# First layernorm's normalise step moved from VectorE to ScalarE, with its shift computed on GpSimd

A Trainium2 kernel in raw Bass, reviewed for correctness before it was run.

## The reference

~~~python
import numpy as np
import jax
import jax.numpy as jnp
def _softmax(x, axis=-1):
    return jax.nn.softmax(x, axis=axis)
def _gelu(x):
    return jax.nn.gelu(x, approximate=True)
def _silu(x):
    return jax.nn.silu(x)
def _sigmoid(x):
    return jax.nn.sigmoid(x)
def _layernorm(x, axis=-1, eps=1e-05):
    m = jnp.mean(x, axis=axis, keepdims=True)
    v = jnp.var(x, axis=axis, keepdims=True)
    return (x - m) / jnp.sqrt(v + eps)
def _scatter_add(tgt, idx, src, axis=0):
    return tgt.at[idx].add(src)
def _segment_sum(src, seg, n):
    return jax.ops.segment_sum(src, seg, n)
kernel_name = 'mk_seq_preln_d1_jaxref_r8_ceba30'
def setup_inputs(seed: int=0):
    np.random.seed(seed)
    _w = jnp.asarray
    def _L0_attn_setup():
        import jax, jax.numpy as jnp
        import numpy as np
        H = 16
        EPS_DEN = 1e-06
        def _decay_scan(x, decay, init):
            xT = jnp.moveaxis(x, 2, 0)
            def step(s, xt):
                s = decay * s + xt
                return (s, s)
            _, ys = jax.lax.scan(step, init, xT)
            return jnp.moveaxis(ys, 0, 2)
        def _phi(z):
            return jax.nn.elu(z) + 1.0
        def _reference_tuple_inner(x, w_qkv, w_out, decay_param):
            B, T, Hid = x.shape
            D = Hid // H
            qkv = x @ w_qkv
            q, k, v = jnp.split(qkv, 3, axis=-1)
            def to_bhtd(t):
                return t.reshape(B, T, H, D).transpose(0, 2, 1, 3)
            q = _phi(to_bhtd(q))
            k = _phi(to_bhtd(k))
            v = to_bhtd(v)
            decay = jax.nn.sigmoid(decay_param).reshape(1, H, 1)
            init = jnp.zeros((B, H, D), dtype=x.dtype)
            running_kv = _decay_scan(k * v, decay, init)
            running_ksum = _decay_scan(k, decay, init)
            den = jnp.clip(jnp.sum(q * running_ksum, axis=-1, keepdims=True), EPS_DEN, None)
            out = q * running_kv / den
            out = out.transpose(0, 2, 1, 3).reshape(B, T, Hid) @ w_out
            new_kv = running_kv[:, :, -1, :]
            new_ksum = running_ksum[:, :, -1, :]
            return (out, new_kv, new_ksum)
        key = jax.random.key(seed)
        k1, k2, k3 = jax.random.split(key, 3)
        x = jax.random.normal(k1, (2, 512, 256), dtype=jnp.float32)
        w_qkv = jax.random.normal(k2, (256, 768), dtype=jnp.float32) * 0.02
        w_out = jax.random.normal(k3, (256, 256), dtype=jnp.float32) * 0.02
        decay_param = jnp.full((H,), 0.95, dtype=jnp.float32)
        return {'x': x, 'w_qkv': w_qkv, 'w_out': w_out, 'decay_param': decay_param}
    _L0_attn_in = _L0_attn_setup()
    def _L0_ffn_setup():
        import jax, jax.numpy as jnp
        import numpy as np
        B, S, H = (1, 64, 256)
        I = 192
        E = 32
        K = 4
        SCALE = 1.8
        key = jax.random.key(seed)
        ks = jax.random.split(key, 9)
        init = lambda k, shape: jax.random.normal(k, shape, jnp.float32) * (1.0 / np.sqrt(shape[-1]))
        return {'x': jax.random.normal(ks[0], (B, S, H), jnp.float32), 'router_w': init(ks[1], (E, H)), 'router_b': jnp.zeros((E,), jnp.float32), 'gate_w': init(ks[2], (E, I, H)), 'up_w': init(ks[3], (E, I, H)), 'down_w': init(ks[4], (E, H, I)), 'shared_gate_w': init(ks[5], (I, H)), 'shared_up_w': init(ks[6], (I, H)), 'shared_down_w': init(ks[7], (H, I))}
    _L0_ffn_in = _L0_ffn_setup()
    _d = {'L0_attn_x': _L0_attn_in['x'], 'L0_attn_w_qkv': _L0_attn_in['w_qkv'], 'L0_attn_w_out': _L0_attn_in['w_out'], 'L0_attn_decay_param': _L0_attn_in['decay_param'], 'L0_ffn_router_w': _L0_ffn_in['router_w'], 'L0_ffn_router_b': _L0_ffn_in['router_b'], 'L0_ffn_gate_w': _L0_ffn_in['gate_w'], 'L0_ffn_up_w': _L0_ffn_in['up_w'], 'L0_ffn_down_w': _L0_ffn_in['down_w'], 'L0_ffn_shared_gate_w': _L0_ffn_in['shared_gate_w'], 'L0_ffn_shared_up_w': _L0_ffn_in['shared_up_w'], 'L0_ffn_shared_down_w': _L0_ffn_in['shared_down_w']}
    _x0 = _d['L0_attn_x']
    _d['L0_attn_x'] = jax.random.normal(jax.random.fold_in(jax.random.key(seed), 1), (8, 512, 256), dtype=_x0.dtype)
    del _x0
    return _d
def reference(L0_attn_x, L0_attn_w_qkv, L0_attn_w_out, L0_attn_decay_param, L0_ffn_router_w, L0_ffn_router_b, L0_ffn_gate_w, L0_ffn_up_w, L0_ffn_down_w, L0_ffn_shared_gate_w, L0_ffn_shared_up_w, L0_ffn_shared_down_w):
    def _L0_attn_ref(x, w_qkv, w_out, decay_param):
        import jax, jax.numpy as jnp
        import numpy as np
        H = 16
        EPS_DEN = 1e-06
        def _decay_scan(x, decay, init):
            xT = jnp.moveaxis(x, 2, 0)
            def step(s, xt):
                s = decay * s + xt
                return (s, s)
            _, ys = jax.lax.scan(step, init, xT)
            return jnp.moveaxis(ys, 0, 2)
        def _phi(z):
            return jax.nn.elu(z) + 1.0
        def _reference_tuple_inner(x, w_qkv, w_out, decay_param):
            B, T, Hid = x.shape
            D = Hid // H
            qkv = x @ w_qkv
            q, k, v = jnp.split(qkv, 3, axis=-1)
            def to_bhtd(t):
                return t.reshape(B, T, H, D).transpose(0, 2, 1, 3)
            q = _phi(to_bhtd(q))
            k = _phi(to_bhtd(k))
            v = to_bhtd(v)
            decay = jax.nn.sigmoid(decay_param).reshape(1, H, 1)
            init = jnp.zeros((B, H, D), dtype=x.dtype)
            running_kv = _decay_scan(k * v, decay, init)
            running_ksum = _decay_scan(k, decay, init)
            den = jnp.clip(jnp.sum(q * running_ksum, axis=-1, keepdims=True), EPS_DEN, None)
            out = q * running_kv / den
            out = out.transpose(0, 2, 1, 3).reshape(B, T, Hid) @ w_out
            new_kv = running_kv[:, :, -1, :]
            new_ksum = running_ksum[:, :, -1, :]
            return (out, new_kv, new_ksum)
        return _reference_tuple_inner(x, w_qkv, w_out, decay_param)[0]
    def _L0_ffn_ref(x, router_w, router_b, gate_w, up_w, down_w, shared_gate_w, shared_up_w, shared_down_w):
        import jax, jax.numpy as jnp
        import numpy as np
        B, S, H = (1, 64, 256)
        I = 192
        E = 32
        K = 4
        SCALE = 1.8
        b, s, h = x.shape
        xf = x.reshape(-1, h).astype(jnp.float32)
        logits = xf @ router_w.T + router_b
        top_vals, top_idx = jax.lax.top_k(logits, K)
        rw = jax.nn.softmax(top_vals, axis=-1) * SCALE
        combine = jnp.einsum('tke,tk->te', jax.nn.one_hot(top_idx, E, dtype=xf.dtype), rw)
        g = jax.nn.silu(jnp.einsum('th,eih->tei', xf, gate_w))
        u = jnp.einsum('th,eih->tei', xf, up_w)
        routed = jnp.einsum('tei,ehi,te->th', g * u, down_w, combine)
        sg = jax.nn.silu(xf @ shared_gate_w.T)
        su = xf @ shared_up_w.T
        shared = sg * su @ shared_down_w.T
        return (routed + shared).reshape(b, s, h)
    x = L0_attn_x
    x = x + _L0_attn_ref(_layernorm(x, axis=-1), L0_attn_w_qkv, L0_attn_w_out, L0_attn_decay_param)
    x = x + _L0_ffn_ref(_layernorm(x, axis=-1), L0_ffn_router_w, L0_ffn_router_b, L0_ffn_gate_w, L0_ffn_up_w, L0_ffn_down_w, L0_ffn_shared_gate_w, L0_ffn_shared_up_w, L0_ffn_shared_down_w)
    return x
_drawn_inputs = setup_inputs
def setup_inputs(seed=0):
    import zlib
    import numpy as np
    out = dict(_drawn_inputs(seed))
    spreads = {'L0_attn_decay_param': (0.949999988079071, 0.6), 'L0_ffn_router_b': (0.0, 0.1)}
    factors = {'L0_attn_w_qkv': 3.524, 'L0_attn_w_out': 3.43}
    for name, (base, spread) in spreads.items():
        noise = np.random.default_rng([zlib.crc32(name.encode()), seed]).standard_normal(out[name].shape)
        drawn = base * np.exp(spread * noise) if base else spread * noise
        out[name] = jnp.asarray(drawn.astype(out[name].dtype))
    for name, factor in factors.items():
        out[name] = (out[name] * factor).astype(out[name].dtype)
    return out
~~~

## The kernel before

This version passed the check below.

Parts that the change does not touch are left out, as marked.

~~~python
import concourse.bass as bass
from concourse import mybir
from contextlib import ExitStack
def moe_block(nc, x, w_qkv, w_out, decay_param, router_w, router_b, gate_w, up_w, down_w,
              shared_gate_w, shared_up_w, shared_down_w, out):
    f32, f16, i32, u32 = mybir.dt.float32, mybir.dt.float16, mybir.dt.int32, mybir.dt.uint32
    ALU = mybir.AluOpType
    ACT = mybir.ActivationFunctionType
    AX = mybir.AxisListType
    P = 128
    NB, S, H = x.shape
    T = NB * S
    NT = T // P
    TS = S // P
    HC = H // P
    HEADS = decay_param.shape[0]
    D = H // HEADS
    E, I, _ = gate_w.shape
    K = 4
    LN_EPS = 1e-5
    DEN_EPS = 1e-6
    IC = I - P
    GU = 2 * I
    GUW = HC * 2 * GU
    DNW = 4 * H
    EW = GUW + DNW
    NE = E + 1
    PREP = 3
    EARLY = PREP * NB
    ROUTED = T * K // P + E
    TILES = ROUTED + NT
    ROUND = 4
    SCALE = 1.8
    xv = x.rearrange("b (j p) h -> b p j h", p=P)
    ctx = ExitStack()
    with ctx:
        def sb(name, shape, dt):
            return ctx.enter_context(nc.sbuf_tensor(name, shape, dt))
        def ps(name, shape, dt=f32):
            return ctx.enter_context(nc.psum_tensor(name, shape, dt))
        def sem(name):
            return ctx.enter_context(nc.semaphore(name))
        xn2_dram = nc.dram_tensor("xn2_scratch", [T, 2 * H], f16, kind="Internal").ap()
        TERMS = K + 1
        y_dram = nc.dram_tensor("y_scratch", [T * TERMS + ROUTED * P, H], f32, kind="Internal").ap()
# ... lines 46 to 50 left out
        W = sb("W", [P, NE * EW], f16)
        LATE = (NE - EARLY) * EW // 2
        late = W[:, EARLY * EW:NE * EW].bitcast(f32)
        ARENA = 8960
# ... lines 55 to 60 left out
                assert at[0] <= size, (at[0], size)
                return region[:, a:at[0]]
            return carve
        carve = carver(late, LATE)
        xnT = carve(HC * S).rearrange("p (c t) -> p c t", c=HC)
        wqkv_sb = carve(HC * 3 * H).rearrange("p (c n) -> p c n", c=HC)
        wout_sb = carve(HC * H).rearrange("p (c n) -> p c n", c=HC)
        kv = [carve(S) for _ in range(HC)]
        kphi = [carve(S) for _ in range(HC)]
        qks = [carve(S) for _ in range(HC)]
        qphi = [carve(S) for _ in range(HC)]
        ksum = [carve(S) for _ in range(HC)]
        kvsum = [carve(S) for _ in range(HC)]
        attn_words = carve(HC * S)
        attnT = attn_words.rearrange("p (c t) -> p c t", c=HC)
        rden_rows = attn_words.rearrange("p (j h) -> p j h", j=TS)
        xn = carve(TS * H).rearrange("p (j h) -> p j h", j=TS)
        blockones_at = carve(P)
        rden = carve(TS * HEADS)
        carve = carver(arena, ARENA)
        gu_nat = carve(PREP * 3 * H).rearrange("p (e m h) -> p e m h", e=PREP, m=3)
        dn_nat = carve(PREP * HC * (I + IC)).rearrange("p (e c i) -> p e c i", e=PREP, c=HC)
        x_sb = [carve(TS * H).rearrange("p (j h) -> p j h", j=TS) for _ in range(2)]
        x1_sb = carve(TS * H).rearrange("p (j h) -> p j h", j=TS)
        xn2 = x1_sb
        xn2_split = carve(TS * H).bitcast(f16).rearrange("p (j s h) -> p j s h", j=TS, s=2)
        xT2 = [carve(H).bitcast(f16).rearrange("p (s c t) -> p s c t", s=2, c=HC) for _ in range(2)]
        STAGED = PREP * (3 * H + HC * (I + IC))
        carve = carver(arena[:, STAGED:], ARENA - STAGED)
        chosen = [carve(E * NT // 2).bitcast(f16) for _ in range(K)]
        dest = carve(E * NT)
        picked = carve(E * NT)
        wide = [carve(2 * H) for _ in range(2)]
        carve = carver(arena[:, STAGED:], K * E * NT // 2)
        lo_hot = [carve(K * P).rearrange("p (k s) -> p k s", k=K) for _ in range(2)]
        DVE_HOT = K - 1
        hi_hot = [carve(ROUTED) for _ in range(DVE_HOT)]
# ... lines 98 to 169 left out
        psG = [psK, psQ]
        psA = [psV, psT[2]]
        psY = [psD[:, 0, 0:H], psD[:, 1, 0:H]]
        consts_loaded = sem("consts_loaded")
        wattn_loaded = sem("wattn_loaded")
        x_loaded = [sem(f"x_loaded{n}") for n in range(2)]
        residual_loaded = sem("residual_loaded")
        wstage_loaded = sem("wstage_loaded")
        x1_stored = sem("x1_stored")
        xn2_stored = sem("xn2_stored")
        setup_pool = sem("setup_pool")
        consts_made = sem("consts_made")
        setup_mm = sem("setup_mm")
        setup_act = sem("setup_act")
        setup_dve = sem("setup_dve")
        ln_stats = [sem(f"ln_stats{n}") for n in range(2)]
        ln_aggr = [sem(f"ln_aggr{n}") for n in range(2)]
        ln_vare = [sem(f"ln_vare{n}") for n in range(2)]
        ln_rstd = [sem(f"ln_rstd{n}") for n in range(2)]
        xn_ready = sem("xn_ready")
        xn_transposed = sem("xn_transposed")
        xnT_ready = sem("xnT_ready")
        k_ready, q_ready, v_ready = sem("k_ready"), sem("q_ready"), sem("v_ready")
        k_acted, q_acted = sem("k_acted"), sem("q_acted")
        kphi_done, kv_done, ksum_done = sem("kphi_done"), sem("kv_done"), sem("ksum_done")
        qphi_done, kvsum_done = sem("qphi_done"), sem("kvsum_done")
        qks_done, qkv_done = sem("qks_done"), sem("qkv_done")
        den_ready = sem("den_ready")
        den_clipped, den_inverted = sem("den_clipped"), sem("den_inverted")
        rden_spread, rden_turned = sem("rden_spread"), sem("rden_turned")
        attn_done = sem("attn_done")
        proj_ready = sem("proj_ready")
        x1_done = sem("x1_done")
        xn2_ready = sem("xn2_ready")
        hi_done = sem("hi_done")
        split_done = sem("split_done")
        xn2_transposed = sem("xn2_transposed")
# ... lines 207 to 238 left out
        R_ROUNDS, S_ROUNDS = ROUTED // ROUND, NT // ROUND
        ALL_ROUNDS = R_ROUNDS + S_ROUNDS
# ... lines 241 to 257 left out
        class Step:
            def __init__(self, b, parity, half, before=True, now=True, after=True):
                self.b, self.parity, self.half = b, parity, half
                self.before, self.now, self.after = before, now, after
# ... lines 262 to 271 left out
        SLOTS = [("prep", n) for n in range(3)] + [("xn", c) for c in range(HC)] + [("prep", n) for n in range(3, 6)] \
# ... lines 273 to 284 left out
        def wait_bank(eng, kind, n, st):
# ... lines 286 to 292 left out
            elif slot % 3 < HC:
                eng.wait_ge(*evacuated("xn", slot % 3, -1))
        def load_experts(eng, which):
            routed = PREP if which is not None else E % PREP
            if which is None:
                which = bass.ds(E - routed, routed)
            for src, dst in ((gate_w[which, 0:P], gu_nat[:, 0:routed, 0]), (gate_w[which, P:I], gu_nat[0:IC, 0:routed, 1]),
                             (up_w[which, 0:P - IC], gu_nat[IC:P, 0:routed, 1]), (up_w[which, P - IC:I], gu_nat[:, 0:routed, 2])):
                eng.dma_start(dst, src.rearrange("e p h -> p e h")).then_inc(wstage_loaded, 16)
            for q in range(routed):
                eng.dma_start(dn_nat[:, q, :, 0:I], down_w[which][q:q + 1].rearrange("e (c p) i -> p (e c) i", p=P)).then_inc(wstage_loaded, 16)
            if routed < PREP:
                for src, dst in ((shared_gate_w[0:P], gu_nat[:, routed, 0]), (shared_gate_w[P:I], gu_nat[0:IC, routed, 1]),
                                 (shared_up_w[0:P - IC], gu_nat[IC:P, routed, 1]), (shared_up_w[P - IC:I], gu_nat[:, routed, 2])):
                    eng.dma_start(dst, src).then_inc(wstage_loaded, 16)
                eng.dma_start(dn_nat[:, routed, :, 0:I], shared_down_w.rearrange("(c p) i -> p c i", p=P)).then_inc(wstage_loaded, 16)
        WSTAGE = 16 * (4 + PREP)
        LATE_STEPS = range(NB + 1, -(-NE // PREP))
        LAST_WSTAGE = WSTAGE * LATE_STEPS[-1] + WSTAGE + 16 * 4
        def staged(b):
            return LAST_WSTAGE if isinstance(b, int) and b == LATE_STEPS[-1] else WSTAGE * b + WSTAGE
        WS = 256.0
        @block.sync
        def _(sp):
            def sp_round(i, kind):
# ... lines 318 to 347 left out
                if isinstance(i, int) and i == ALL_ROUNDS:
                    for c in range(ROUND):
                        sp.wait_ge(out_stored[c], 16 * S_ROUNDS)
            sp.dma_start(x_sb[0], xv[0]).then_inc(x_loaded[0], 16)
            sp.dma_start(wqkv_sb, w_qkv.rearrange("(c p) n -> p c n", p=P)).then_inc(wattn_loaded, 16)
            sp.dma_start(x_sb[1], xv[1]).then_inc(x_loaded[1], 16)
            load_experts(sp, bass.ds(0, PREP))
            def step(st):
# ... lines 356 to 382 left out
        def _(pool):
# ... lines 384 to 386 left out
            nc.gpsimd.memset(mhalf[:, :], -0.5).then_inc(consts_made, 1)
            nc.gpsimd.memset(zero[:, :], 0.0).then_inc(consts_made, 1)
            nc.gpsimd.memset(eps[:, :], LN_EPS).then_inc(consts_made, 1)
            pool.wait_ge(setup_pool, 2)
            nc.gpsimd.affine_select(out=ident32[:, :], in_=ident32[:, :], compare_op=ALU.not_equal, fill=1.0,
                                    base=0, pattern=[[-1, P]], channel_multiplier=1).then_inc(consts_made, 1)
            hv = headsel.rearrange("p (h d) -> p h d", d=D)
            nc.gpsimd.affine_select(out=hv, in_=hv, compare_op=ALU.not_equal, fill=1.0,
                                    base=0, pattern=[[-1, HEADS], [0, D]], channel_multiplier=1).then_inc(consts_made, 1)
            pool.wait_ge(consts_made, 6)
            nc.gpsimd.tensor_copy(ident16[:, :], ident32[:, :]).then_inc(consts_made, 1)
            nc.gpsimd.iota(iota_i[:, :], [[1, ROUTED]], base=0, channel_multiplier=0).then_inc(setup_pool, 1)
# ... lines 399 to 402 left out
            nc.gpsimd.iota(gtab[:, 0:K * NT], [[P, K * NT]], base=P, channel_multiplier=1).then_inc(setup_pool, 1)
            pool.wait_ge(setup_pool, 6)
            nc.gpsimd.tensor_copy(iota_e[:, :], iota_i[:, 0:E]).then_inc(route_made, 1)
            nc.gpsimd.tensor_copy(iota_s[:, :], iota_i[:, :]).then_inc(route_made, 1)
# ... lines 407 to 412 left out
            def hold(semaphore, value):
                if not isinstance(value, int):
                    value = pool.to_reg(value)
                    pool.wait_ge(route_made, 9)
                pool.wait_ge(semaphore, value)
            def pool_round(i, kind):
                for c in range(ROUND):
# ... lines 420 to 423 left out
                    if kind_of(t - ROUND, i, kind) == "routed":
                        hold(scur_done, t - ROUND + 1)
                        nc.gpsimd.indirect_dma_start(y_dram[:, :], bass.IndirectOffsetOnAxis(ap=scur[:, c:c + 1], axis=0), y_sb[c], None).then_inc(y_stored[c], 16)
                for c in range(ROUND):
                    t = ROUND * i + c
                    if kind_of(t - 1, i, kind) == "shared":
                        j, r = t - 1 - ROUTED, (c - 1) % ROUND
                        pool.wait_ge(terms_scaled, j + 1)
                        nc.gpsimd.tensor_tensor(terms[r][:, 1:3], terms[r][:, 1:3], terms[r][:, 3:5], ALU.add).then_inc(pairs_added, 1)
                        pool.wait_ge(pairs_added, j + 1)
                        nc.gpsimd.tensor_tensor(terms[r][:, 1], terms[r][:, 1], terms[r][:, 2], ALU.add).then_inc(terms_added, 1)
            def gather(c):
                nc.gpsimd.indirect_dma_start(xg[c], None, xn2_dram[:, :], bass.IndirectOffsetOnAxis(ap=gcur[:, c:c + 1], axis=0)).then_inc(xg_loaded[c], 16)
            def root(n, b):
                pool.wait_ge(ln_aggr[n], TS * b + TS)
                nc.gpsimd.tensor_tensor(vare[n][:, :], mv[n][:, :, 1], eps[:, :], ALU.add).then_inc(ln_vare[n], 1)
                pool.wait_ge(ln_vare[n], b + 1)
                nc.gpsimd.tensor_tensor(rstd[n][:, :], vare[n][:, :], mhalf[:, :], ALU.pow).then_inc(ln_rstd[n], 1)
            def double_tail(b):
                pool.wait_ge(wstage_loaded, staged(b))
                nc.gpsimd.tensor_tensor(dn_nat[:, :, :, I:I + IC], dn_nat[:, :, :, P:I],
                                        zero[:, :].unsqueeze(1).unsqueeze(1).to_broadcast([P, PREP, HC, IC]), ALU.add).then_inc(tail_doubled, 1)
            def k_sum_product(b, c):
                pool.wait_ge(qphi_done, HC * b + c + 1)
                pool.wait_ge(ksum_done, HC * b + c + 1)
                nc.gpsimd.tensor_tensor(qks[c], qphi[c], ksum[c], ALU.mult).then_inc(qks_done, 1)
            def kv_sum_product(b, c):
                pool.wait_ge(kvsum_done, HC * b + c + 1)
                nc.gpsimd.tensor_tensor(kvsum[c], qphi[c], kvsum[c], ALU.mult).then_inc(qkv_done, 1)
            def step(st):
                b = st.b
                if st.after:
                    root(0, b + 1)
                if st.now:
                    k_sum_product(b, 0)
                double_tail(b)
                if st.before:
# ... lines 461 to 463 left out
                if st.before:
                    pool.wait_ge(hi_done, b)
                    nc.gpsimd.tensor_tensor(xn2_split[:, :, 1], xn2, xn2_split[:, :, 0], ALU.subtract).then_inc(split_done, 1)
                if st.now:
                    k_sum_product(b, 1)
# ... lines 469 to 471 left out
            for b in LATE_STEPS:
                double_tail(b)
                for n in range(9):
                    m = 9 * b + n
                    hi, lo, width = w_halves(PREP * b + n // 3, n % 3)
                    pool.wait_ge(prep_hi, m + 1)
                    nc.gpsimd.tensor_tensor(lo, wide[m % 2][:, 0:width], hi, ALU.subtract).then_inc(prep_lo, 1)
            pool.wait_ge(xn2_stored, 16 * NB)
            pool.wait_ge(prep_transposed, 9 * (LATE_STEPS[-1] + 1))
            hold(gcur_done, 1)
            for c in range(ROUND):
# ... lines 483 to 485 left out
        def _(act):
            act.dma_start(decay_in[:, :], decay_param.rearrange("(h o) -> h o", o=1)).then_inc(consts_loaded, 16)
            act.dma_start(rb_row[:, :], router_b.rearrange("(o e) -> o e", o=1)).then_inc(consts_loaded, 16)
            act.dma_start(rw_nat, router_w).then_inc(consts_loaded, 16)
            act.dma_start(wout_sb, w_out.rearrange("(c p) n -> p c n", p=P)).then_inc(wattn_loaded, 16)
            act.wait_ge(setup_mm, 1)
            nc.scalar.activation(decay[:, :], psK[:, 0:HC], ACT.Exp, scale=-1.0).then_inc(setup_act, 1)
            nc.scalar.activation(blockones, psQ[:, 0:P], ACT.Copy).then_inc(setup_act, 1)
            nc.scalar.activation(rb[:, :], psV[:, 0:E], ACT.Copy).then_inc(setup_act, 1)
            nc.scalar.activation(rwT[:, :, 0, :], psD[:, 0, 0:HC * E].rearrange("p (c e) -> p c e", c=HC), ACT.Copy).then_inc(setup_act, 1)
            def act_round(i, kind):
                for c in range(ROUND):
                    t = ROUND * i + c
                    if kind_of(t, i, kind):
                        act.wait_ge(gu_ready, t + 1)
                        nc.scalar.activation(gate[c % 2], psG[c % 2][:, 0:I], ACT.Silu, scale=1 / WS).then_inc(silu_done, 1)
                    if kind_of(t - 1, i, kind):
                        u = (c - 1) % 2
                        act.wait_ge(a_turned, t)
                        nc.scalar.activation(aT_hi[u], psA[u][:, 0:P], ACT.Copy).then_inc(aT_hi_done, 1)
                        nc.scalar.activation(aT_tail[u][0:IC], psA[u][0:IC, P:2 * P], ACT.Copy).then_inc(aT_hi_done, 1)
                    if kind_of(t - 2, i, kind) == "routed":
                        u = c % 2
                        y = (c - 2) % ROUND
                        act.wait_ge(y_ready, t - 1)
                        if kind or t - 2 >= ROUND:
                            act.wait_ge(y_stored[y], 16 * (i if c >= 2 else i - 1))
                        nc.scalar.activation(y_sb[y], psY[u], ACT.Copy, scale=1 / WS).then_inc(y_done, 1)
                        nc.scalar.activation(scur[:, y:y + 1], stab[:, bass.ds(t - 2, 1)], ACT.Copy).then_inc(scur_done, 1)
                    if kind_of(t - 1, i, kind) == "shared":
                        j, r = t - 1 - ROUTED, (c - 1) % ROUND
                        act.wait_ge(terms_loaded[r], 16 * ((i if c >= 1 else i - 1) - R_ROUNDS + 1))
                        for k in range(1, K):
                            last = nc.scalar.activation(terms[r][:, k], terms[r][:, k], ACT.Copy, scale=share[:, bass.ds(j, 1), k])
                        last.then_inc(terms_scaled, 1)
            def xn_out(b):
                for c in range(HC):
                    act.wait_ge(xn_transposed, HC * b + c + 1)
                    nc.scalar.activation(xnT[:, c, :], bank_of("xn", c)[:, :], ACT.Copy).then_inc(xnT_ready, 1)
            def prep_out(b, n):
                act.wait_ge(prep_transposed, 9 * b + n + 1)
                dst, _, width = w_halves(PREP * b + n // 3, n % 3)
                nc.scalar.activation(dst, bank_of("prep", n)[:, 0:width], ACT.Copy, scale=WS).then_inc(prep_hi, 1)
            def k_parts(b, c):
                act.wait_ge(k_ready, HC * b + c + 1)
                nc.scalar.activation(kv[c], psK[:, :], ACT.Exp)
                nc.scalar.activation(kphi[c], psK[:, :], ACT.Relu).then_inc(k_acted, 1)
            def q_parts(b, c):
                act.wait_ge(q_ready, HC * b + c + 1)
                nc.scalar.activation(qks[c], psQ[:, :], ACT.Exp)
                nc.scalar.activation(qphi[c], psQ[:, :], ACT.Relu).then_inc(q_acted, 1)
            def step(st):
                b = st.b
                if st.before and st.after:
                    act.wait_ge(xn_ready, TS * b)
                    act.dma_start(x_sb[1 - st.parity], xv[bass.ds(b + 1, 1)].rearrange("o p j h -> p (o j) h")).then_inc(x_loaded[1 - st.parity], 16)
                if st.now:
                    k_parts(b, 0)
                if st.before:
                    act.wait_ge(den_inverted, b)
                    nc.scalar.activation(attn_words.rearrange("p (n d) -> p n d", d=D), rden[:, :].unsqueeze(2).to_broadcast([P, TS * HEADS, D]), ACT.Copy).then_inc(rden_spread, 1)
                if st.now:
                    q_parts(b, 0)
                    k_parts(b, 1)
                prep_out(b, 0)
                if st.now:
                    q_parts(b, 1)
                prep_out(b, 1)
                if st.before:
                    act.wait_ge(xn2_ready, TS * b)
                    if not st.now:
                        act.wait_ge(xn2_stored, 16 * (b - 1))
                    nc.scalar.activation(xn2_split[:, :, 0], xn2, ACT.Copy).then_inc(hi_done, 1)
                prep_out(b, 2)
                if st.after:
                    xn_out(b + 1)
                prep_out(b, 3)
                prep_out(b, 4)
                prep_out(b, 5)
                if st.before:
                    for j in range(TS):
                        act.wait_ge(xn2_transposed, TS * (b - 1) + j + 1)
                        nc.scalar.activation(xT2[j % 2].rearrange("p s c t -> p (s c t)"),
                                             bank_of("xn2", j)[:, 0:H].bitcast(f16), ACT.Copy).then_inc(xT2_ready, 1)
                for n in range(6, 9):
                    prep_out(b, n)
            xn_out(0)
            steps(act, step)
            act.wait_ge(share_shifted, 1)
            nc.scalar.activation(share[:, :, :], share[:, :, :], ACT.Exp).then_inc(share_exp, 1)
            def late_out(b, n):
                m = 9 * b + n
                hi, _, width = w_halves(PREP * b + n // 3, n % 3)
                act.wait_ge(prep_transposed, m + 1)
                if m >= 9 * LATE_STEPS[0] + 2:
                    act.wait_ge(prep_lo, m - 1)
                nc.scalar.activation(wide[m % 2][:, 0:width], psT[n % 3][:, 0:width], ACT.Copy, scale=WS)
                nc.scalar.activation(hi, psT[n % 3][:, 0:width], ACT.Copy, scale=WS).then_inc(prep_hi, 1)
            def hot(j, parity):
                k = K - 1
                if not (isinstance(j, int) and j < 2):
                    act.wait_ge(placed, K * j - K)
                nc.scalar.activation(last_hi_hot[parity], iota_s[:, :], ACT.Abs, bias=minus_hi[:, k, bass.ds(j, 1)]).then_inc(distances, 1)
                act.wait_ge(distances, j + 1)
                nc.scalar.activation(last_hi_hot[parity], last_hi_hot[parity], ACT.Relu, bias=number[:, bass.ds(K * j + k, 1)],
                                     scale=minus_number[:, bass.ds(K * j + k, 1)]).then_inc(act_hot_done, 1)
            for n in range(9):
                late_out(LATE_STEPS[0], n)
            act.wait_ge(slots_ready, 2)
            hot(0, 0)
            for n in range(9):
# ... lines 597 to 603 left out
        def _(dve):
            def norm_stats(n, src, b):
                for j in range(TS):
                    nc.vector.bn_stats(stats[n][:, j], src[:, j]).then_inc(ln_stats[n], 1)
                wait_apart(dve, ln_stats[n], TS * b + TS)
                for j in range(TS):
                    nc.vector.bn_aggr(mv[n][:, j], stats[n][:, j]).then_inc(ln_aggr[n], 1)
            dve.wait_ge(x_loaded[0], 16)
            norm_stats(0, x_sb[0], 0)
            dve.wait_ge(setup_act, 4)
            nc.vector.tensor_scalar(decay[:, :], decay[:, :], 1.0, None, ALU.add).then_inc(setup_dve, 1)
            nc.vector.tensor_tensor(rwT[:, :, 1, :], psD[:, 0, 0:HC * E].rearrange("p (c e) -> p c e", c=HC),
                                    rwT[:, :, 0, :], ALU.subtract).then_inc(setup_dve, 1)
            dve.wait_ge(setup_dve, 2)
            nc.vector.memset(logits[:, :, :], 0.0).then_inc(logits_done, 1)
            nc.vector.reciprocal(decay[:, :], decay[:, :]).then_inc(setup_dve, 1)
            dve.wait_ge(setup_dve, 3)
            def norm(n, dst, src, b, done):
                dve.wait_ge(ln_rstd[n], b + 1)
                for j in range(TS):
                    nc.vector.tensor_scalar(dst[:, j], src[:, j], mv[n][:, j, 0:1], rstd[n][:, j:j + 1],
                                            ALU.subtract, ALU.mult).then_inc(done, 1)
            def phi(b, c):
                n = HC * b + c
# ... lines 628 to 631 left out
                dve.wait_ge(kphi_done, n + 1)
                nc.vector.tensor_tensor_scan(ksum[c], decay[:, c:c + 1].to_broadcast([P, S]), kphi[c], 0.0, ALU.mult, ALU.add).then_inc(ksum_done, 1)
            def k_times_v(b, c):
                dve.wait_ge(v_ready, HC * b + c + 1)
                if not (isinstance(b, int) and b == 0):
                    dve.wait_ge(attn_done, HC * b)
                nc.vector.tensor_tensor(kv[c], psV[:, :], kphi[c], ALU.mult).then_inc(kv_done, 1)
            def kv_sum(b, c):
                dve.wait_ge(kv_done, HC * b + c + 1)
                nc.vector.tensor_tensor_scan(kvsum[c], decay[:, c:c + 1].to_broadcast([P, S]), kv[c], 0.0, ALU.mult, ALU.add).then_inc(kvsum_done, 1)
            def prep_out(b, n):
                dve.wait_ge(prep_hi, 9 * b + n + 1)
                hi, dst, width = w_halves(PREP * b + n // 3, n % 3)
                nc.vector.scalar_tensor_tensor(dst, bank_of("prep", n)[:, 0:width], WS, hi, ALU.mult, ALU.subtract).then_inc(prep_lo, 1)
            def step(st):
                b = st.b
# ... lines 648 to 652 left out
                if st.after:
                    dve.wait_ge(x_loaded[1 - st.parity], 16 * ((st.half if st.parity == 0 else st.half + 1) + 1))
                    norm_stats(0, x_sb[1 - st.parity], b + 1)
                if st.before:
                    for c in range(HC):
                        if c == 0:
                            dve.wait_ge(rden_turned, b)
                            dve.wait_ge(qkv_done, HC * b)
                        nc.vector.tensor_tensor(attnT[:, c, :], kvsum[c], psD[:, c, :], ALU.mult).then_inc(attn_done, 1)
                if st.now:
                    phi(b, 0)
                    k_times_v(b, 0)
                if st.before:
                    for h in range(2):
                        if h == 0:
                            dve.wait_ge(residual_loaded, 16 * b)
                        dve.wait_ge(proj_ready, 2 * (b - 1) + h + 1)
                        nc.vector.tensor_tensor(x1_sb[:, 2 * h:2 * h + 2], psD[:, h, :].rearrange("p (j h) -> p j h", h=H),
                                                x1_sb[:, 2 * h:2 * h + 2], ALU.add).then_inc(x1_done, 1)
                    dve.wait_ge(x1_done, 2 * b)
                    norm_stats(1, x1_sb, b - 1)
                if st.after:
                    dve.wait_ge(xn_transposed, HC * b + HC)
                    norm(0, xn, x_sb[1 - st.parity], b + 1, xn_ready)
                if st.now:
                    kv_sum(b, 0)
                prep_out(b, 0)
                if st.before:
                    dve.wait_ge(x1_stored, 16 * b)
                    norm(1, xn2, x1_sb, b - 1, xn2_ready)
                for n in range(1, 6):
                    prep_out(b, n)
                if st.now:
                    phi(b, 1)
                    k_times_v(b, 1)
                    kv_sum(b, 1)
                if st.before:
                    dve.wait_ge(logits_ready, TS * b)
                    nc.vector.tensor_tensor(logits[:, :, :], psD[:, 0, 0:TS * E].rearrange("p (j e) -> p j e", e=E),
                                            rb[:, :].unsqueeze(1).to_broadcast([P, TS, E]), ALU.add).then_inc(logits_done, 1)
                for n in range(6, 9):
                    prep_out(b, n)
# ... lines 695 to 709 left out
            def dispatch():
# ... lines 711 to 715 left out
                link(v.tensor_copy(share_sum[:, :], topv[:, :, 0]))
                v.tensor_tensor(share[:, :, :], topv[:, :, :], share_sum[:, :].unsqueeze(2).to_broadcast([P, NT, K]), ALU.subtract).then_inc(share_shifted, 1)
                for k in range(K):
                    v.tensor_tensor(chosen[k].rearrange("p (e j) -> p e j", e=E), topi[:, :, k].unsqueeze(1).to_broadcast([P, E, NT]),
                                    iota_e[:, :].unsqueeze(2).to_broadcast([P, E, NT]), ALU.is_equal).then_inc(chosen_done, 1)
                dve.wait_ge(ranks_ready, 1)
                link(v.tensor_tensor_scan(dest, one[:, :].to_broadcast([P, E * NT]), psD[:, :, :].rearrange("p a b -> p (a b)"), 0.0, ALU.mult, ALU.add))
# ... lines 723 to 745 left out
                link(v.scalar_tensor_tensor(lo, hi, -float(P), flat, ALU.mult, ALU.add))
                v.tensor_scalar(rest[:, 0:K * NT], hi, -1.0, None, ALU.mult).then_inc(slots_ready, 1)
                v.tensor_scalar(minus_number, number[:, :], -1.0, None, ALU.mult).then_inc(slots_ready, 1)
                for n in range(2):
                    v.tensor_scalar((counts, shift)[n][:, :], tile_end[:, :], row[:, n:n + 1], None, ALU.is_le, ALU.add, accum_out=owner[:, n:n + 1]).then_inc(owner_done, 1)
                dve.wait_ge(owner_turned, 1)
                v.memset(owner_i[:, 0:2], 0)
                v.tensor_scalar(owner_i[:, 2:], psD[0:1, 0, 0:ROUTED], float(E - 1), float(EW), ALU.min, ALU.mult).then_inc(owner_ready, 1)
                def hot(j, parity, first):
                    col = bass.ds(j, 1)
                    if not first:
# ... lines 757 to 759 left out
                    for k in range(DVE_HOT):
                        n = K * j + k
                        if not (first and j == 0):
                            dve.wait_ge(placed, n - K + 1)
                        v.tensor_scalar(hi_hot[k], iota_s[:, :], slot_hi[:, k, col], number[:, bass.ds(n, 1)], ALU.is_equal, ALU.mult).then_inc(hot_done, 1)
                hot(0, 0, True)
                hot(1, 1, True)
# ... lines 767 to 788 left out
                link(v.reciprocal(share_sum[:, :], share_sum[:, :]))
                v.scalar_tensor_tensor(share[:, :, :], share[:, :, :], SCALE, share_sum[:, :].unsqueeze(2).to_broadcast([P, NT, K]), ALU.mult, ALU.mult).then_inc(share_done, 1)
                dve.wait_ge(share_done, 1)
            def turn_out(tile, c, kind):
# ... lines 793 to 796 left out
            def dve_round(i, kind):
                if isinstance(i, int) and i == 0:
                    turn_out(0, 0, None)
                for c in range(ROUND):
# ... lines 801 to 803 left out
                    if kind_of(t - 2, i, kind) == "shared":
                        j, r = t - 2 - ROUTED, (c - 2) % ROUND
                        dve.wait_ge(terms_added, j + 1)
                        nc.vector.scalar_tensor_tensor(terms[r][:, 0], terms[r][:, 0], share[:, bass.ds(j, 1), 0], terms[r][:, 1], ALU.mult, ALU.add).then_inc(o_started, 1)
                    if kind_of(t, i, kind):
                        dve.wait_ge(silu_done, t + 1)
                        nc.vector.scalar_tensor_tensor(act32[c % 2], psG[c % 2][:, I:GU], 1 / WS, gate[c % 2], ALU.mult, ALU.mult).then_inc(a_done, 1)
                    if kind_of(t - 1, i, kind):
                        u = (c - 1) % 2
                        dve.wait_ge(aT_hi_done, 2 * t)
                        nc.vector.tensor_tensor(aT_lo[u], psA[u][:, 0:P], aT_hi[u], ALU.subtract)
                        nc.vector.tensor_tensor(aT_tail[u][IC:P], psA[u][0:IC, P:2 * P], aT_tail[u][0:IC], ALU.subtract).then_inc(aT_lo_done, 1)
                    if kind_of(t - 2, i, kind) == "shared":
                        j, r = t - 2 - ROUTED, (c - 2) % ROUND
                        if kind or j >= ROUND:
                            dve.wait_ge(out_stored[r], 16 * ((i if c >= 2 else i - 1) - R_ROUNDS))
                        dve.wait_ge(o_started, j + 1)
                        dve.wait_ge(y_ready, t - 1)
                        nc.vector.scalar_tensor_tensor(o_sb[r], psY[c % 2], 1 / WS, terms[r][:, 0], ALU.mult, ALU.add).then_inc(o_done, 1)
            norm(0, xn, x_sb[0], 0, xn_ready)
            steps(dve, step)
            dispatch()
            rounds(dve, dve_round)
        @block.tensor
        def _(pe):
            pe.wait_ge(consts_made, 7)
            pe.wait_ge(consts_loaded, 48)
            for c in range(HC):
                nc.tensor.matmul(psK[:, c:c + 1], headsel[:, c * P:(c + 1) * P], decay_in[:, :], start=True, stop=True)
            nc.tensor.matmul(psQ[:, 0:P], headsel[:, 0:P], headsel[:, 0:P], start=True, stop=True)
            nc.tensor.matmul(psV[:, 0:E], ones_row, rb_row[:, :], start=True, stop=True)
            for c in range(HC):
                last = nc.tensor.transpose(psD[:, 0, c * E:(c + 1) * E], rw_nat[:, c * P:(c + 1) * P], ident32[0:E, 0:E])
            last.then_inc(setup_mm, 1)
            def xn_in(b):
                pe.wait_ge(xn_ready, TS * b + TS)
                for c in range(HC):
                    for j in range(TS):
                        last = nc.tensor.transpose(bank_of("xn", c)[:, j * P:(j + 1) * P], xn[:, j, c * P:(c + 1) * P], ident32[:, :])
                    last.then_inc(xn_transposed, 1)
            def prep_in(st, n, late=False):
                if n == 0:
# ... lines 846 to 862 left out
            def late_and_dispatch():
# ... lines 864 to 878 left out
                last.then_inc(owner_turned, 1)
                def hot(j, parity, first=False, last=False):
                    for k in range(K):
                        if k < DVE_HOT:
                            pe.wait_ge(hot_done, DVE_HOT * j + k + 1)
                        else:
                            pe.wait_ge(act_hot_done, j + 1)
                        nc.tensor.matmul(psV[:, 0:ROUTED], lo_hot[parity][:, k], hi_hot[k] if k < DVE_HOT else last_hi_hot[parity], start=(first and k == 0), stop=(last and k == K - 1)).then_inc(placed, 1)
                hot(0, 0, first=True)
                assert len(LATE_STEPS) == 2
# ... lines 889 to 1034 left out
_INS = ['L0_attn_x', 'L0_attn_w_qkv', 'L0_attn_w_out', 'L0_attn_decay_param', 'L0_ffn_router_w', 'L0_ffn_router_b',
        'L0_ffn_gate_w', 'L0_ffn_up_w', 'L0_ffn_down_w', 'L0_ffn_shared_gate_w', 'L0_ffn_shared_up_w', 'L0_ffn_shared_down_w']
_OUTS = [((8, 512, 256), 'float32')]
def kernel(**inputs):
# ... lines 1039 to 1044 left out
    for name in _INS:
        a = _np.ascontiguousarray(inputs[name])
        arrays[f"in_{name}_dram"] = a
        args.append(nc.dram_tensor(f"in_{name}_dram", a.shape, _mybir.dt.from_np(a.dtype), kind="ExternalInput").ap())
    for i, (shape, dtype) in enumerate(_OUTS):
        dt = _mybir.dt.from_np(_np.dtype(dtype))
        args.append(nc.dram_tensor(f"out_{i}_dram", shape, dt, kind="ExternalOutput").ap())
# ... lines 1052 to 1056 left out
~~~

## The change

The change takes the elementwise part of the first layernorm off VectorE. GpSimd's `root` now also forms `ln_shift = -mean * rstd`, and ScalarE writes `xn` as `Identity(rstd * x + ln_shift)` with per-partition scale and bias. VectorE keeps only the statistics, so its time in each step goes to the scans, products and weight preparation. Two new semaphores serve this: `shift_made` orders GpSimd's in-place subtract after its multiply, and `shift_ready` hands the shift from GpSimd to ScalarE.

~~~diff
--- before.py
+++ after.py
@@ -75,8 +75,9 @@
         attnT = attn_words.rearrange("p (c t) -> p c t", c=HC)
         rden_rows = attn_words.rearrange("p (j h) -> p j h", j=TS)
         xn = carve(TS * H).rearrange("p (j h) -> p j h", j=TS)
         blockones_at = carve(P)
+        ln_shift = carve(TS)
         rden = carve(TS * HEADS)
         carve = carver(arena, ARENA)
         gu_nat = carve(PREP * 3 * H).rearrange("p (e m h) -> p e m h", e=PREP, m=3)
         dn_nat = carve(PREP * HC * (I + IC)).rearrange("p (e c i) -> p e c i", e=PREP, c=HC)
@@ -184,8 +185,9 @@
         setup_dve = sem("setup_dve")
         ln_stats = [sem(f"ln_stats{n}") for n in range(2)]
         ln_aggr = [sem(f"ln_aggr{n}") for n in range(2)]
         ln_vare = [sem(f"ln_vare{n}") for n in range(2)]
+        shift_made, shift_ready = sem("shift_made"), sem("shift_ready")
         ln_rstd = [sem(f"ln_rstd{n}") for n in range(2)]
         xn_ready = sem("xn_ready")
         xn_transposed = sem("xn_transposed")
         xnT_ready = sem("xnT_ready")
@@ -438,8 +440,13 @@
                 pool.wait_ge(ln_aggr[n], TS * b + TS)
                 nc.gpsimd.tensor_tensor(vare[n][:, :], mv[n][:, :, 1], eps[:, :], ALU.add).then_inc(ln_vare[n], 1)
                 pool.wait_ge(ln_vare[n], b + 1)
                 nc.gpsimd.tensor_tensor(rstd[n][:, :], vare[n][:, :], mhalf[:, :], ALU.pow).then_inc(ln_rstd[n], 1)
+                if n == 0:
+                    pool.wait_ge(ln_rstd[n], b + 1)
+                    nc.gpsimd.tensor_tensor(ln_shift, mv[n][:, :, 0], rstd[n][:, :], ALU.mult).then_inc(shift_made, 1)
+                    pool.wait_ge(shift_made, b + 1)
+                    nc.gpsimd.tensor_tensor(ln_shift, zero[:, :].to_broadcast([P, TS]), ln_shift, ALU.subtract).then_inc(shift_ready, 1)
             def double_tail(b):
                 pool.wait_ge(wstage_loaded, staged(b))
                 nc.gpsimd.tensor_tensor(dn_nat[:, :, :, I:I + IC], dn_nat[:, :, :, P:I],
                                         zero[:, :].unsqueeze(1).unsqueeze(1).to_broadcast([P, PREP, HC, IC]), ALU.add).then_inc(tail_doubled, 1)
@@ -525,8 +532,12 @@
             def prep_out(b, n):
                 act.wait_ge(prep_transposed, 9 * b + n + 1)
                 dst, _, width = w_halves(PREP * b + n // 3, n % 3)
                 nc.scalar.activation(dst, bank_of("prep", n)[:, 0:width], ACT.Copy, scale=WS).then_inc(prep_hi, 1)
+            def first_norm(b, src):
+                act.wait_ge(shift_ready, b + 1)
+                for j in range(TS):
+                    nc.scalar.activation(xn[:, j], src[:, j], ACT.Identity, scale=rstd[0][:, j:j + 1], bias=ln_shift[:, j:j + 1]).then_inc(xn_ready, 1)
             def k_parts(b, c):
                 act.wait_ge(k_ready, HC * b + c + 1)
                 nc.scalar.activation(kv[c], psK[:, :], ACT.Exp)
                 nc.scalar.activation(kphi[c], psK[:, :], ACT.Relu).then_inc(k_acted, 1)
@@ -546,8 +557,11 @@
                     nc.scalar.activation(attn_words.rearrange("p (n d) -> p n d", d=D), rden[:, :].unsqueeze(2).to_broadcast([P, TS * HEADS, D]), ACT.Copy).then_inc(rden_spread, 1)
                 if st.now:
                     q_parts(b, 0)
                     k_parts(b, 1)
+                if st.after:
+                    act.wait_ge(xn_transposed, HC * b + HC)
+                    first_norm(b + 1, x_sb[1 - st.parity])
                 prep_out(b, 0)
                 if st.now:
                     q_parts(b, 1)
                 prep_out(b, 1)
@@ -568,8 +582,9 @@
                         nc.scalar.activation(xT2[j % 2].rearrange("p s c t -> p (s c t)"),
                                              bank_of("xn2", j)[:, 0:H].bitcast(f16), ACT.Copy).then_inc(xT2_ready, 1)
                 for n in range(6, 9):
                     prep_out(b, n)
+            first_norm(0, x_sb[0])
             xn_out(0)
             steps(act, step)
             act.wait_ge(share_shifted, 1)
             nc.scalar.activation(share[:, :, :], share[:, :, :], ACT.Exp).then_inc(share_exp, 1)
@@ -670,11 +685,8 @@
                         nc.vector.tensor_tensor(x1_sb[:, 2 * h:2 * h + 2], psD[:, h, :].rearrange("p (j h) -> p j h", h=H),
                                                 x1_sb[:, 2 * h:2 * h + 2], ALU.add).then_inc(x1_done, 1)
                     dve.wait_ge(x1_done, 2 * b)
                     norm_stats(1, x1_sb, b - 1)
-                if st.after:
-                    dve.wait_ge(xn_transposed, HC * b + HC)
-                    norm(0, xn, x_sb[1 - st.parity], b + 1, xn_ready)
                 if st.now:
                     kv_sum(b, 0)
                 prep_out(b, 0)
                 if st.before:
@@ -819,9 +831,8 @@
                             dve.wait_ge(out_stored[r], 16 * ((i if c >= 2 else i - 1) - R_ROUNDS))
                         dve.wait_ge(o_started, j + 1)
                         dve.wait_ge(y_ready, t - 1)
                         nc.vector.scalar_tensor_tensor(o_sb[r], psY[c % 2], 1 / WS, terms[r][:, 0], ALU.mult, ALU.add).then_inc(o_done, 1)
-            norm(0, xn, x_sb[0], 0, xn_ready)
             steps(dve, step)
             dispatch()
             rounds(dve, dve_round)
         @block.tensor
~~~

## The check

The check is the build for the chip, then a run in the instruction-level simulator with its race detector on. The run must end, and the outputs must be finite and agree with the reference within bounds. The ways it can end:

A. it passes
B. a data race: two accesses to the same memory (SBUF, PSUM or DRAM) that nothing orders, a PSUM bank conflict among them
C. a semaphore race: a wait that different increments can meet, or an increment or clear that is not ordered with a wait and can change what the wait sees
D. deadlock or hang: instructions wait on each other for ever, whether the build finds the cycle, the simulator stops, or the run times out
E. NaN or inf turns up in an output or on the way
F. wrong values: finite, but they differ from the reference by more than the check allows
G. a read of memory that was never written or still holds another tile's data, or an access out of bounds
H. the build refuses the kernel: no space, an operand or instruction that the hardware rules do not allow, or a check of the builder such as low-precision accumulation
I. the chip stops the program with an error

## The review, before the run

**Space.** `LATE` is (33 − 24) · 2560 / 2 = 11520 words. The carve reaches 11392 after `blockones_at`, 11396 after `ln_shift` and 11460 after `rden`, so it fits. `ln_shift` lies in expert 32's weights, which are written only in late step 10. ScalarE's own `hi` write there follows its last read of `ln_shift`, and GpSimd's `lo` waits for `prep_hi`. Safe.

**Shift chain.** The multiply waits for `ln_rstd[n] >= b + 1`, the in-place subtract for `shift_made >= b + 1`, and ScalarE for `shift_ready >= b + 1`. Each semaphore gets one increment per batch from one engine, so the counts match.

**`xn`.** `xn_ready` still gets TS = 4 increments per batch, now all from ScalarE. Overwriting waits for `act.wait_ge(xn_transposed, HC * b + HC)`, as the old VectorE code did. Safe.

**`x_sb`.** The reload in step b waits for `xn_ready >= TS * b`, so batch b−1's norm has read that buffer. VectorE's statistics reads precede that norm through `ln_aggr` and `shift_ready`. Safe.

**Deadlock.** In step b, ScalarE waits on GpSimd's `root(0, b + 1)`, the first thing in GpSimd's step. That waits on VectorE's `norm_stats`, which stands early in VectorE's step and reads an x load that has already been issued, by SyncE for step 0 and by ScalarE for later steps. No cycle is visible.

**Operands and numerics.** Pointer scale and pointer bias are both already used in this kernel. `x*rstd - mean*rstd` in fp32 costs only rounding.

**Reuse of `mv[0]`, `rstd[0]` and `ln_shift`.** Each has a single copy, rewritten for every batch. Before the change, VectorE ran `norm(0, ...)` itself. Its `dve.wait_ge(ln_rstd[n], b + 1)` proved that GpSimd had read the variance in `mv[0]`. The wait on `ln_stats` inside the next `norm_stats` then kept its `bn_aggr` behind VectorE's own reads of `mv[0]` and `rstd[0]`. Both calls are now gone from VectorE, so another edge must replace them.

- *Step b ≥ 1.* In step b−1 ScalarE runs `first_norm(b)` before `prep_out(b-1, 0)`. VectorE's `prep_out` waits for `prep_hi`, 9(b−1)+1 through 9(b−1)+9, before it reaches step b. ScalarE is in order, so `norm_stats(0, ..., b + 1)` comes after `first_norm(b)` and after the GpSimd reads behind `shift_ready`. Ordered.

- *Step 0.* VectorE computes batch 0's statistics, waits for `setup_act >= 4` and `setup_dve >= 3`, and enters `steps(dve, step)`. The `setup_act` increments precede `first_norm(0)` on ScalarE. The hidden lines at the top of `step` probably hold the denominator clip and reciprocal under `st.before`, which is false here. The next wait is `x_loaded[1] >= 16`, met by a SyncE load that waited for nothing. `norm_stats(0, x_sb[1], 1)` then runs, and its `bn_aggr` overwrites `mv[0]`.

Nothing orders that write after GpSimd's batch-0 reads in `root(0, 0)`. Those are the variance read `mv[n][:, :, 1]` and the new mean read `mv[n][:, :, 0]`. GpSimd waits for `ln_aggr[0] >= 4`, which orders its reads only after the first write.

The same hole reaches ScalarE. GpSimd's `root(0, 1)` starts at `ln_aggr[0] >= 8`, an event from VectorE alone. It rewrites `rstd[0]` and `ln_shift` while `first_norm(0)` may still be in its four activations. `shift_ready` orders GpSimd to ScalarE, and no edge returns in step 0. Engines synchronise only through semaphores, as the Trainium skill's "Trainium Architecture — The Big Picture" states.

**Least trusted place.** The boundary between the VectorE prologue and step 0, where `norm(0, xn, x_sb[0], 0, xn_ready)` was removed. A wait on VectorE there for batch 0's norm, such as `xn_ready >= TS`, before the second `norm_stats(0, ...)` would order both. Only an undisplayed wait could close this. If the detector missed it, batch 0 could be normalised with batch 1's statistics.

A 6%, B 86%, C 2%, D 2%, E 0.5%, F 2%, G 0.5%, H 1%, I 0%.

Forecast: B

## The result

The version failed with a data race.

~~~text
RaceCondition: Single-core race (core 0)
WRITE(mv0) without proper synchronization with prior op READ(mv0) which is Pool instruction #28, but this WRITE is only synchronized with Pool instructions through #14.
Prior Instruction I-474 :  PL TensorTensor wait:S[ln_aggr0]>=4 out=[dt.float32@vare0_set:[[4, 128], [1, 4]]] in=[dt.float32@mv0_set+1:[[8, 128], [2, 4]], dt.float32@eps_set:[[4, 128], [1, 4]]] op=AluOpType.add  update:S[ln_vare0]++1
Current Instruction I-2088 : DVE BNStatsAggregate out=[dt.float32@mv0_set:[[8, 128], [1, 2]]] in=[dt.float32@stats0_set:[[24, 128], [1, 6]]]  update:S[ln_aggr0]++1
~~~

## The repair

A later version passed the same check. Against the failing version:

~~~diff
--- before.py
+++ after.py
@@ -434,18 +434,20 @@
                         nc.gpsimd.tensor_tensor(terms[r][:, 1:3], terms[r][:, 1:3], terms[r][:, 3:5], ALU.add).then_inc(pairs_added, 1)
                         pool.wait_ge(pairs_added, j + 1)
                         nc.gpsimd.tensor_tensor(terms[r][:, 1], terms[r][:, 1], terms[r][:, 2], ALU.add).then_inc(terms_added, 1)
             def gather(c):
                 nc.gpsimd.indirect_dma_start(xg[c], None, xn2_dram[:, :], bass.IndirectOffsetOnAxis(ap=gcur[:, c:c + 1], axis=0)).then_inc(xg_loaded[c], 16)
             def root(n, b):
                 pool.wait_ge(ln_aggr[n], TS * b + TS)
                 nc.gpsimd.tensor_tensor(vare[n][:, :], mv[n][:, :, 1], eps[:, :], ALU.add).then_inc(ln_vare[n], 1)
                 pool.wait_ge(ln_vare[n], b + 1)
+                if n == 0 and not (isinstance(b, int) and b == 0):
+                    pool.wait_ge(xn_ready, TS * b)
                 nc.gpsimd.tensor_tensor(rstd[n][:, :], vare[n][:, :], mhalf[:, :], ALU.pow).then_inc(ln_rstd[n], 1)
                 if n == 0:
                     pool.wait_ge(ln_rstd[n], b + 1)
                     nc.gpsimd.tensor_tensor(ln_shift, mv[n][:, :, 0], rstd[n][:, :], ALU.mult).then_inc(shift_made, 1)
                     pool.wait_ge(shift_made, b + 1)
                     nc.gpsimd.tensor_tensor(ln_shift, zero[:, :].to_broadcast([P, TS]), ln_shift, ALU.subtract).then_inc(shift_ready, 1)
             def double_tail(b):
                 pool.wait_ge(wstage_loaded, staged(b))
                 nc.gpsimd.tensor_tensor(dn_nat[:, :, :, I:I + IC], dn_nat[:, :, :, P:I],
@@ -614,18 +616,20 @@
             with act.Fori(5, NT // 2) as i:
                 hot(2 * i, 0)
                 hot(2 * i + 1, 1)
             rounds(act, act_round)
         @block.vector
         def _(dve):
             def norm_stats(n, src, b):
                 for j in range(TS):
                     nc.vector.bn_stats(stats[n][:, j], src[:, j]).then_inc(ln_stats[n], 1)
+                if n == 0 and not (isinstance(b, int) and b == 0):
+                    dve.wait_ge(shift_ready, b)
                 wait_apart(dve, ln_stats[n], TS * b + TS)
                 for j in range(TS):
                     nc.vector.bn_aggr(mv[n][:, j], stats[n][:, j]).then_inc(ln_aggr[n], 1)
             dve.wait_ge(x_loaded[0], 16)
             norm_stats(0, x_sb[0], 0)
             dve.wait_ge(setup_act, 4)
             nc.vector.tensor_scalar(decay[:, :], decay[:, :], 1.0, None, ALU.add).then_inc(setup_dve, 1)
             nc.vector.tensor_tensor(rwT[:, :, 1, :], psD[:, 0, 0:HC * E].rearrange("p (c e) -> p c e", c=HC),
                                     rwT[:, :, 0, :], ALU.subtract).then_inc(setup_dve, 1)
~~~

## Which parts matter

Each of these was run through the same check:

- only the part of the repair at lines 443 to 443 (from `nc.gpsimd.tensor_tensor(rstd[n][:, :], vare[n][:, :], mhalf[:, :], ALU`) of the failing version: failed with a data race, as before
- only the part of the repair at lines 623 to 623 (from `wait_apart(dve, ln_stats[n], TS * b + TS)`) of the failing version: failed with a data race ("RaceCondition: Single-core race (core 0) / WRITE(rstd0) without proper synchronization with prior op READ(rstd0) which is Activation instruction #9, but this WRITE is only synchronized with Activation instructions through #8. / Prior Instruction I-955 : ACT Activation wait:S[shift_ready]>=1 out=[dt.float32@W_set+40960:[[42240, 128], [1, 256]]] in=[dt.float32@arena_set+3840:[[8960, 128], [1, 256]], dt.float32@W_set+42112:[[42240, 128], [1, 1]], dt.float32@rstd0_set:[[4, 128], [1, 1]], 0] func=ActivationFunctionType.Identity  update:S[xn_ready]++1")

## Why

**The fault.** `mv[0]`, `rstd[0]` and `ln_shift` each have one copy, rewritten for every batch. Before the change, VectorE ran `norm(0, xn, x_sb[0], 0, xn_ready)` before `steps(dve, step)`. Its `dve.wait_ge(ln_rstd[n], b + 1)` put GpSimd's variance read before anything VectorE did later. The wait on `ln_stats` inside the next `norm_stats` kept its `bn_aggr` behind VectorE's own reads of `mv[0]` and `rstd[0]`. The change moved the reading to GpSimd and ScalarE and removed that call, and no wait took its place.

**How the message arises.** VectorE writes batch 0's statistics, and its four `bn_aggr` bring `ln_aggr[0]` to 4. GpSimd's `root` may then read `mv[0]`. The prior instruction is that read: it waits `S[ln_aggr0]>=4` and reads `mv0_set+1` with step 2, the four variances.

VectorE meanwhile passes `setup_act` and `setup_dve`, enters step 0, waits for `x_loaded[1]` and calls `norm_stats(0, x_sb[1 - st.parity], b + 1)`. The first `bn_aggr` of a later `norm_stats(0, ...)` writes `mv0_set` at offset 0, two words per partition. From the code this is batch 1's. The detector finds VectorE ordered behind GpSimd only "through #14", while the read is #28. That fits VectorE knowing only of GpSimd's setup work, through `consts_made`, TensorE and `setup_act`; this reading of #14 is inferred.

**The second hole.** GpSimd's `root(0, 1)` starts on `ln_aggr[0] >= 8`, which VectorE alone produces. Its `pow` rewrites `rstd[0]`, and the next lines rewrite `ln_shift`, while `first_norm(0, x_sb[0])` may still be reading both. The run with only the VectorE wait shows this for `rstd[0]`. It stops at a `WRITE(rstd0)` against an activation that waits `S[shift_ready]>=1` and reads `rstd0_set`, the first of `first_norm(0)`. The message does not print the writer; the only writer of `rstd[0]` in the code shown is the `pow` line.

**The repair.** `dve.wait_ge(shift_ready, b)` stands before the `bn_aggr` of batch b. `shift_ready` reaches b only after `root(0, b - 1)` has made both reads of `mv[0]`, so the overwrite is ordered. `pool.wait_ge(xn_ready, TS * b)` stands before the `pow` of batch b. `xn_ready` reaches `TS * b` only after ScalarE's four activations of batch b−1. GpSimd writes `ln_shift` after the `pow`, so that buffer is covered too.

Both are real ordering edges rather than a way to quiet the check. The runs of parts show that neither of the two passes alone. The GpSimd wait alone left the first kind of failure, a data race as before. The VectorE wait alone moved the failure to `rstd0`. Neither added line is idle.

**Not settled.** The repair waits in every batch after the first. Whether batches from 2 on need it is not shown: there `prep_hi` already seems to put VectorE behind `first_norm`. A single VectorE wait on `xn_ready >= TS * b` before the `bn_aggr` should also close both holes, because GpSimd's next `root` follows from those `bn_aggr` (not run).

## On a chip

The hazard is real on a chip: the skill page "Trainium Architecture — The Big Picture" says the engines run in parallel, each with its own instruction stream, and synchronise only through semaphores. If VectorE or GpSimd ran ahead in step 0, batch 0 could be normalised with some of batch 1's mean, reciprocal deviation or shift, with no error raised by anything in this code. Whether the real timing would let that happen was not run.

## The review in hindsight

The review was right in letter, buffer and place. The deciding step was to ask what the removed VectorE calls had ordered besides their own work: "Both calls are now gone from VectorE, so another edge must replace them." It then tried step b ≥ 1, found `prep_hi` as a substitute, and tried step 0 separately, where no such wait comes first.

The first race it named, the second batch's `bn_aggr` against the variance read `mv[n][:, :, 1]`, is the pair in the tool's message. The second, `rstd[0]` rewritten under `first_norm(0)`, is the failure of the run with only the VectorE wait. Its space count is borne out as well: the message places the bias at `W_set+42112`, which is 30720 + 11392.

Its proposed wait on `xn_ready >= TS` differs from the repair's two waits; it looks sufficient for step 0 but was not run.

## What to carry to other kernels

When work moves from one engine to another, list what the removed instructions ordered by their waits and by their engine's program order, and find a new edge for each. For a single-copy buffer rewritten every trip, look for the edge from the last reader back to the next writer, not only from writer to reader. Check the boundary between prologue and first trip on its own, since an edge that later trips get by chance can be missing there. One handover may need more than one return edge: here the statistics and the reciprocal deviation had different readers, and neither of the repair's waits alone passed.
